# A change to a kernel

A Trainium2 kernel in raw Bass. Each change is traced through the code before it is run; then its result is given, and at the end why.

## The inputs

The reference program's inputs, by name, type and shape:

~~~text
x: float32 [8, 100, 1024]
ctx_2048: float32 [8, 722, 1024]
L0_attn_Wq: float32 [1024, 1024]
L0_attn_Wk: float32 [1024, 1024]
L0_attn_Wv: float32 [1024, 2048]
L0_attn_Wg: float32 [1024, 2048]
L0_attn_Wo: float32 [2048, 1024]
L0_attn_g_norm_weight: float32 [256]
L0_xattn_wq: float32 [1024, 2048]
L0_xattn_wk: float32 [1024, 512]
L0_xattn_wv: float32 [1024, 512]
L0_xattn_wo: float32 [2048, 1024]
L0_xattn_wk_ctx: float32 [1024, 512]
L0_xattn_wv_ctx: float32 [1024, 512]
L0_xattn_q_norm_w: float32 [128]
L0_xattn_k_norm_w: float32 [128]
L0_ffn_w_gate: float32 [4096, 1024]
L0_ffn_w_up: float32 [4096, 1024]
L0_ffn_w_down: float32 [1024, 4096]
~~~

## The kernel

This version passes the check below. Parts that the changes do not touch are left out, as marked.

~~~python
from contextlib import ExitStack
import numpy as np
import concourse.bass as bass
from concourse import mybir
F32 = mybir.dt.float32
F32R = mybir.dt.float32r
ALU = mybir.AluOpType
ACT = mybir.ActivationFunctionType
AX = mybir.AxisListType
ds = bass.ds
P = 128
B, T, D = 8, 100, 1024
# ... lines 13 to 16 left out
QH_N, KV_N, HD = 16, 4, 128
GRP = QH_N // KV_N
CTX = 722
KEYS = CTX + T
# ... lines 21 to 27 left out
RING = 4
KC = -(-KEYS // P)
LASTC = KEYS - (KC - 1) * P
# ... lines 31 to 34 left out
U_V = U_QK + QH_N + KV_N
# ... lines 36 to 62 left out
def unit_matmuls(c, pe, slot, bank, xh, xl, before=None, k_first=False):
# ... lines 64 to 93 left out
def phase_constants(c, nc):
    with nc.Block() as block:
# ... lines 96 to 100 left out
        def _(pool):
# ... lines 102 to 104 left out
            pool.memset(c.ONES_HD[:], 1.0 / HD)
            pool.memset(c.EPS5[:], 1e-5)
            pool.memset(c.EPS6[:], 1e-6)
def phase_context(c, nc):
    with ExitStack() as ctx:
        sb = lambda name, shape, dt=F32: ctx.enter_context(nc.sbuf_tensor(name, shape, dt))
        sem = lambda name: ctx.enter_context(nc.semaphore(name))
# ... lines 112 to 116 left out
        KS = room[:, at:at + 2 * KV_N * CA].rearrange("p (e v t) -> p e v t", e=2, v=KV_N)
# ... lines 118 to 123 left out
        VS = sb("VS", [P, 3, KV_N * HD])
        chunk_in, chunk_hi, chunk_lo = sem("chunk_in"), sem("chunk_hi"), sem("chunk_lo")
        k_raw, k_sq, k_sq_hi, k_sq_lo, k_var, k_ln, k_rs, k_out = (sem(n) for n in (
            "k_raw", "k_sq", "k_sq_hi", "k_sq_lo", "k_var", "k_ln", "k_rs", "k_out"))
        v_raw, v_out, v_stored = sem("v_raw"), sem("v_out"), sem("v_stored")
        k_stored = [sem("k_stored0"), sem("k_stored1")]
# ... lines 130 to 132 left out
        with nc.Block() as block:
# ... lines 134 to 144 left out
            def _(sp):
# ... lines 146 to 150 left out
                def store(b, e):
# ... lines 152 to 157 left out
                    for t in range(3):
                        rows = min(P, w - t * P)
                        dst = c.vscr[ds(b, 1), :, 0:rows, 3 * e + t, :]
                        sp.dma_start(dst.rearrange("a v p d -> p (a v) d"),
                                     VS[0:rows, t, :].rearrange("p (v d) -> p v d", v=KV_N)
# ... lines 163 to 188 left out
            def _(act):
# ... lines 190 to 196 left out
                def body(b, last):
                    for e in range(2):
                        w, n0 = width[e], 4 * e
                        for h in range(KV_N):
# ... lines 201 to 212 left out
                        for h in range(KV_N):
# ... lines 214 to 217 left out
                act.preload_act_table_set("natural_log_exp_and_others")
# ... lines 219 to 293 left out
            def _(pe):
# ... lines 295 to 325 left out
                with pe.Fori(0, B) as b:
                    for e in range(2):
                        pe.wait_ge(chunk_lo, 2 * b + (e + 2))
                        for h in range(KV_N):
# ... lines 330 to 337 left out
def phase_retention(c, nc):
    with ExitStack() as ctx:
        sb = lambda name, shape, dt=F32: ctx.enter_context(nc.sbuf_tensor(name, shape, dt))
        sem = lambda name: ctx.enter_context(nc.semaphore(name))
# ... lines 342 to 357 left out
        (x_hi, x_lo, turned, roped, qk_hi, qk_lo, v_hi, v_lo, s_raw, s_masked, s_hi, s_lo,
         gated, o_raw, o_sq, o_sq_sum, o_var, o_ln, o_rs, o_gated, o_normed, o_hi, o_lo, wo_raw,
         r_added, r_summed, mean) = (sem("r_" + n) for n in names)
# ... lines 361 to 373 left out
        with nc.Block() as block:
# ... lines 375 to 382 left out
            def _(act):
# ... lines 384 to 389 left out
                def head(i, first):
# ... lines 391 to 413 left out
                    act.preload_act_table_set("natural_log_exp_and_others")
# ... lines 415 to 620 left out
class LayerNorm:
    def __init__(self, c, nc, ctx, name, SQ, Y, Z):
        sem = lambda n: ctx.enter_context(nc.semaphore(name + n))
        self.c, self.SQ, self.Y, self.Z = c, SQ, Y, Z
        (self.centred, self.squared, self.sq_used, self.ln, self.rs, self.newton, self.normed,
         self.hi, self.lo) = (sem(n) for n in (
# ... lines 627 to 643 left out
    def scalar(self, act, split=True):
# ... lines 645 to 654 left out
        act.preload_act_table_set("natural_log_exp_and_others")
# ... lines 656 to 708 left out
def phase_result(c, nc):
    with ExitStack() as ctx:
        sb = lambda n, shape, dt=F32: ctx.enter_context(nc.sbuf_tensor("e_" + n, shape, dt))
        norm = LayerNorm(c, nc, ctx, "e_", sb("SQ", [P, 4, HALF]), sb("Y", [P, NT])[:],
                         sb("Z", [P, NT])[:])
        stored = ctx.enter_context(nc.semaphore("e_stored"))
        with nc.Block() as block:
# ... lines 716 to 728 left out
            def _(sp):
                for h in range(2):
                    for k in range(0, KT, 2):
                        sp.wait_ge(norm.normed, KT * h + k + 2)
                        cols = slice(h * HALF, (h + 1) * HALF)
                        sp.dma_start(c.out[:, k:k + 2, cols],
                                     c.R[:, k:k + 2, cols]).then_inc(stored, 16)
                sp.wait_ge(stored, 16 * KT)
def phase_heads(c, nc):
    HEADS = QH_N + KV_N
    TURNS = HEADS // 4
    with ExitStack() as ctx:
        sb = lambda n, shape, dt=F32: ctx.enter_context(nc.sbuf_tensor("h_" + n, shape, dt))
        sem = lambda n: ctx.enter_context(nc.semaphore("h_" + n))
# ... lines 743 to 746 left out
        squared, sq_hi, sq_lo, taken, var, ln, rs, roped, out = (sem(n) for n in (
# ... lines 748 to 777 left out
                        pe.wait_ge(c.w_lo, 4 * i + (U_QK + j + 1))
                        unit_matmuls(c, pe, j % 2, 2 * (j % 2), c.XH, c.XL,
                                     (lambda h, k: norm.wait_inputs(pe, h, k))
                                     if j == 0 else None)
                        if not (first and j == 0):
                            variance((j - 1) % 4, i if j > 0 else i - 1)
                turn(0, True)
                with pe.Fori(1, TURNS) as i:
                    turn(i, False)
                variance(3, TURNS - 1)
            @block.scalar
            def _(act):
                def root(j, i):
                    act.wait_ge(var, 4 * i + (j + 2))
                    act.wait_ge(out, 4 * i + (j + 1))
                    rsqrt_from(c, act, halves(RS[:, j % 2, :]), banks2(c, 4 + 2 * (j % 2)),
                               c.EPS6[:], ln, 4 * i + (j + 3)).then_inc(rs, 1)
                act.activation(ONE[:], c.ONES_HD[:], ACT.Copy)
                norm.scalar(act)
                def turn(i, first):
                    for j in range(4):
                        split_hi(c, act, U_QK + j + 2, i, 1)
                        act.wait_ge(sq_lo, 4 * i + (j + 1))
                        act.activation(halves(SQ[:]), banks2(c, 2 * (j % 2)),
                                       ACT.Square).then_inc(squared, 1)
                        act.wait_ge(squared, 4 * i + (j + 1))
                        act.wait_ge(var, 4 * i + (j + 1))
                        act.activation(SQH[:], SQ[:], ACT.Copy).then_inc(sq_hi, 1)
                        if not (first and j == 0):
                            root((j - 1) % 4, i if j > 0 else i - 1)
                turn(0, True)
                with act.Fori(1, TURNS) as i:
                    turn(i, False)
                root(3, TURNS - 1)
            @block.vector
            def _(dve):
                def finish(j, i):
                    dve.wait_ge(roped, 4 * i + (j + 1))
                    dve.wait_ge(rs, 4 * i + (j + 1))
                    dve.tensor_tensor(c.QX[:, ds(4 * NT * i + j * NT, NT)], T1[:, j % 2, :],
                                      RS[:, j % 2, :], ALU.mult).then_inc(out, 1)
                norm.vector(dve)
                def turn(i, first):
                    for j in range(4):
                        split_lo(c, dve, U_QK + j + 2, i, 1)
                        dve.wait_ge(squared, 4 * i + (j + 1))
                        for h in range(2):
                            bank = c.PS[:, 2 * (j % 2) + h, 0:HALF].rearrange(
                                "p (b t) -> p b t", t=T)
                            cols = slice(h * HALF, (h + 1) * HALF)
                            t1 = T1[:, j % 2, cols].rearrange("p (b t) -> p b t", t=T)
                            t2 = T2[:, cols].rearrange("p (b t) -> p b t", t=T)
                            dve.scalar_tensor_tensor(
                                out=t1, in0=bank, scalar=c.NW[:, ds(4 * i + j, 1)],
                                in1=c.COS[:].unsqueeze(1).broadcast_to([P, 4, T]), op0=ALU.mult,
                                op1=ALU.mult)
                            for lo in (0, 64):
                                hi = 64 - lo
                                ins = dve.scalar_tensor_tensor(
                                    out=t2[lo:lo + 64], in0=bank[hi:hi + 64],
                                    scalar=c.NW[lo:lo + 64, ds(4 * i + (HEADS + j), 1)],
                                    in1=c.SIN[lo:lo + 64].unsqueeze(1).broadcast_to([64, 4, T]),
                                    op0=ALU.mult, op1=ALU.mult)
                        ins.then_inc(taken, 1)
                        dve.wait_ge(taken, 4 * i + (j + 3))
                        dve.tensor_tensor(T1[:, j % 2, :], T1[:, j % 2, :], T2[:],
                                          ALU.add).then_inc(roped, 1)
                        dve.wait_ge(sq_hi, 4 * i + (j + 1))
                        dve.tensor_tensor(SQL[:], SQ[:], SQH[:].bitcast(F32),
                                          ALU.subtract).then_inc(sq_lo, 1)
                        if first and j == 0:
                            dve.wait_ge(roped, 1)
                        else:
                            finish((j - 1) % 4, i if j > 0 else i - 1)
                            dve.wait_ge(out, 4 * i + (j + 2))
                turn(0, True)
                with dve.Fori(1, TURNS) as i:
                    turn(i, False)
                finish(3, TURNS - 1)
def phase_self_kv(c, nc):
# ... lines 858 to 864 stand in the diff
                for v in range(KV_N):
                    sp.dma_start(c.kscr[:, v, :, CTX:KEYS].rearrange("b p t -> p b t"),
                                 c.QX[:, (QH_N + v) * NT:(QH_N + v + 1) * NT]
                                 .rearrange("p (b t) -> p b t", t=T)).then_inc(stored, 16)
                sp.wait_ge(stored, 16 * KV_N)
                sp.dma_start(c.KRAW[:], c.kscr[0, 0]).then_inc(c.k_in, 16)
                weight_stream(c, sp, U_V // 2 + 2, 1)
                for m in range(2):
                    sp.wait_ge(copied, m + 1)
                    for v in range(2):
                        for lo, hi, chunk, row in ((0, P - SELF_P, SELF_C, SELF_P),
                                                   (P - SELF_P, T, SELF_C + 1, 0)):
                            sp.dma_start(
# ... lines 878 to 884 stand in the diff
                    for s in range(2):
                        pe.wait_ge(c.w_lo, U_V + 2 * m + s + 1)
                        value_matmuls(c, pe, s, 4 * m)
            @block.scalar
            def _(act):
                for j in range(4):
                    split_hi(c, act, U_V + j + 2)
            @block.vector
            def _(dve):
                for m in range(2):
                    split_lo(c, dve, U_V + 2 * m + 2)
                    split_lo(c, dve, U_V + 2 * m + 3)
                    dve.wait_ge(c.unit_done, U_V + 2 * m + 2 - U_RET)
                    dve.tensor_copy(VT[:, m].rearrange("p (g b) n -> p g (b n)", b=2),
                                    c.PS[0:T, 4 * m:4 * m + 4, :]).then_inc(copied, 1)
def phase_attention(c, nc):
    with ExitStack() as ctx:
        sb = lambda n, shape, dt=F32: ctx.enter_context(nc.sbuf_tensor("a_" + n, shape, dt))
        sem = lambda n: ctx.enter_context(nc.semaphore("a_" + n))
        GT = GRP * T
        KRAW, VRAW = c.KRAW, sb("VRAW", [P, KC, HD])
        at = [0]
        def room(*shape):
            n = int(np.prod(shape))
            dims = "abc"[:len(shape)]
            views = [x[:].rearrange("p k t -> p (k t)")[:, at[0]:at[0] + n].rearrange(
                f"p ({' '.join(dims)}) -> p {' '.join(dims)}",
                **dict(zip(dims, shape))) for x in (c.XH, c.XL)]
            at[0] += n
            return views
        KHL = room(2, KEYS)
        VHL = room(2, KC * HD)
        EHL = room(KC, GT)
        QHL = [sb("QH", [P, 2, GT], F32R), sb("QL", [P, 2, GT], F32R)]
        E = sb("E", [P, RING, GT])
        MX = sb("MX", [T, 2])
        DG = sb("DG", [T, 2, GT], F32R)
        IV, CV = sb("IV", [P, GT]), sb("CV", [P, GT])
        MASK, ID4 = sb("MASK", [T, SELF_P + T], F32R), sb("ID4", [T, GT], F32R)
        NEG, ONE = sb("NEG", [T, P], F32R), sb("ONE", [P, P], F32R)
        k_in = c.k_in
        (v_in, tables, k_hi, k_lo, v_hi, v_lo, q_hi, q_lo, m_raw, maxed, diag, s_raw,
         exped, e_hi, e_lo, weighed, ln, inverted, newton, o_out, zeroed) = (sem(n) for n in (
             "v_in", "tables", "k_hi", "k_lo", "v_hi", "v_lo", "q_hi", "q_lo", "m_raw",
             "maxed", "diag", "s_raw", "exped", "e_hi", "e_lo", "weighed", "ln", "inverted",
             "newton", "o_out", "zeroed"))
        SCALE = float(HD) ** -0.5
        qx = c.QX[:].rearrange("p (h n) -> p h n", n=NT)
        rows = [P] * (KC - 1) + [LASTC]
        MAXIMA_AT = (1, 2, 4, 5)
        KEYS_AT, VALUES_AT = 0, 4
        OUTPUT_AT = 2
        def query_view(b, v):
            return qx[:, GRP * v:GRP * (v + 1), ds(b * T, T)]
        def heads(ap):
            return ap.rearrange("p (h t) -> p h t", h=GRP)
        def after(b, v, last):
            if v + 1 < KV_N:
                return b, v + 1
            return None if last else (b + 1, 0)
        def before(b, v, first):
            if v > 0:
                return b, v - 1
            return None if first else (b - 1, KV_N - 1)
        def chunk_no(b, v, k):
            return KV_N * KC * b, KC * v + k
        def every_batch(eng, body):
            body(0, True, False)
            with eng.Fori(1, B - 1) as b:
                body(b, False, False)
            body(B - 1, False, True)
        with nc.Block() as block:
            @block.gpsimd
            def _(pool):
                pool.memset(VRAW[:, KC - 1, :], 0.0).then_inc(zeroed, 1)
                pool.sem_inc(k_lo, 1)
                pool.sem_inc(v_lo, 1)
                pool.sem_inc(maxed, 2)
                pool.sem_inc(diag, 2)
                pool.sem_inc(exped, RING)
                pool.sem_inc(e_lo, RING)
                pool.sem_inc(weighed, KC)
                pool.sem_inc(o_out, 1)
                def values_lo(b, v):
                    pool.wait_ge(v_hi, 4 * b + (v + 1))
                    pool.tensor_tensor(VHL[1][:, v % 2, :], VRAW[:].rearrange("p k d -> p (k d)"),
                                       VHL[0][:, v % 2, :].bitcast(F32),
                                       ALU.subtract).then_inc(v_lo, 1)
                def diagonal(b, v, j):
                    pool.wait_ge(maxed, 16 * b + (4 * v + j + 3))
                    pool.tensor_tensor(DG[:, v % 2, j * T:(j + 1) * T], c.ID[0:T, 0:T],
                                       MX[:, j % 2:j % 2 + 1].broadcast_to([T, T]),
                                       ALU.mult).then_inc(diag, 1)
                def body(b, first, last):
                    for v in range(KV_N):
                        if (nxt := after(b, v, last)) is not None:
                            for j in range(GRP):
                                diagonal(*nxt, j)
                            values_lo(*nxt)
                for j in range(GRP):
                    diagonal(0, 0, j)
                values_lo(0, 0)
                every_batch(pool, body)
# ... lines 988 to 993 stand in the diff
                            sp.wait_ge(k_lo, 4 * b + (v + 1))
                            sp.dma_start(KRAW[:], c.kscr[ds(b, 1), v]
                                         .rearrange("a p t -> (a p) t")).then_inc(k_in, 16)
                        sp.wait_ge(v_lo, 4 * b + (v + 1))
                        sp.dma_start(VRAW[:, 0:KC - 1, :], c.vscr[ds(b, 1), v, :, 0:KC - 1, :]
                                     .rearrange("a p k d -> (a p) k d")).then_inc(v_in, 16)
                        sp.dma_start(VRAW[0:LASTC, KC - 1, :],
                                     c.vscr[ds(b, 1), v, 0:LASTC, KC - 1, :]
                                     .rearrange("a p d -> (a p) d")).then_inc(v_in, 16)
                every_batch(sp, body)
            @block.tensor
            def _(pe):
                def maxima_scores(b, v, j):
                    if j == 0:
                        pe.wait_ge(q_hi, 4 * b + (v + 1))
                    pe.wait_ge(maxed, 16 * b + (4 * v + j + 1))
                    q, s = QHL[0][:, v % 2, j * T:(j + 1) * T], 2 * (j % 2)
                    pe.matmul(c.PS[0:T, s, 0:KEY_A], q, KHL[0][:, v % 2, 0:KEY_A], start=True,
                              stop=True)
                    pe.matmul(c.PS[0:T, s + 1, 0:KEY_A], q, KHL[0][:, v % 2, KEYS - KEY_A:KEYS],
                              start=True, stop=False, skip_group_check=True)
                    pe.matmul(c.PS[0:T, s + 1, KEY_A - T:KEY_A], ID4[:, 0:T],
                              MASK[:, SELF_P:SELF_P + T], start=False, stop=True,
                              skip_group_check=True).then_inc(m_raw, 1)
                def scores(b, v, k):
                    n, at = chunk_no(b, v, k)
                    out = c.PS[0:rows[k], 4 + at % 2, 0:GT]
                    kh, kl = (x[:, v % 2, k * P:k * P + rows[k]] for x in KHL)
                    qh, ql = (x[:, v % 2, :] for x in QHL)
                    pe.wait_ge(exped, n + (at + 1 + RING - 2))
                    if k == 0:
                        pe.wait_ge(q_lo, 4 * b + (v + 1))
                    pe.matmul(out, kh, qh, start=True, stop=False)
                    pe.matmul(out, kh, ql, start=False, stop=False)
                    pe.matmul(out, kl, qh, start=False, stop=False)
                    if k >= SELF_C:
                        m0 = (k - SELF_C) * P
                        pe.matmul(out, MASK[:, m0:m0 + rows[k]], ID4[:], start=False, stop=False)
                    if k == 0:
                        pe.wait_ge(diag, 16 * b + (4 * v + 4 + 2))
                    pe.matmul(out, NEG[:, 0:rows[k]], DG[:, v % 2, :], start=False,
                              stop=True).then_inc(s_raw, 1)
                def weigh(b, v, k):
                    n, at = chunk_no(b, v, k)
                    pe.wait_ge(e_lo, n + (at + 1 + RING))
                    if k == 0:
                        pe.wait_ge(v_lo, 4 * b + (v + 2))
                        pe.wait_ge(o_out, 4 * b + (v + 1))
                    r = rows[k]
                    vh, vl = (x[0:r, v % 2, k * HD:(k + 1) * HD] for x in VHL)
                    eh, el = (x[0:r, k, :] for x in EHL)
                    out, total = c.PS[:, 6, 0:GT], c.PS[:, 7, 0:GT]
                    pe.matmul(out, vh, eh, start=(k == 0), stop=False)
                    pe.matmul(out, vh, el, start=False, stop=False)
                    pe.matmul(out, vl, eh, start=False, stop=(k == KC - 1))
                    pe.matmul(total, ONE[0:r, :], eh, start=(k == 0), stop=False)
                    pe.matmul(total, ONE[0:r, :], el, start=False,
                              stop=(k == KC - 1)).then_inc(weighed, 1)
                WEIGHED_OF_LAST = {0: (3, 4), 1: (5,), 2: (6,)}
                WEIGHED_OF_OWN = {5: (0, 1), 6: (2,)}
                def body(b, first, last):
                    for v in range(KV_N):
                        nxt, prev = after(b, v, last), before(b, v, first)
                        for k in range(KC):
                            scores(b, v, k)
                            for w in WEIGHED_OF_LAST.get(k, ()) if prev is not None else ():
                                weigh(*prev, w)
                            for w in WEIGHED_OF_OWN.get(k, ()):
                                weigh(b, v, w)
                            if k in MAXIMA_AT and nxt is not None:
                                maxima_scores(*nxt, MAXIMA_AT.index(k))
                pe.wait_ge(tables, 4)
                for j in range(GRP):
                    maxima_scores(0, 0, j)
                every_batch(pe, body)
                for k in range(3, KC):
                    weigh(B - 1, KV_N - 1, k)
            @block.scalar
            def _(act):
                def keys_hi(b, v):
                    act.wait_ge(k_in, 64 * b + 16 * (v + 1))
                    act.activation(KHL[0][:, v % 2, :], KRAW[:], ACT.Copy).then_inc(k_hi, 1)
                    act.activation(heads(QHL[0][:, v % 2, :]), query_view(b, v),
                                   ACT.Copy).then_inc(q_hi, 1)
                def values_hi(b, v):
                    act.wait_ge(v_in, 128 * b + 32 * (v + 1))
                    act.activation(VHL[0][:, v % 2, :], VRAW[:].rearrange("p k d -> p (k d)"),
                                   ACT.Copy).then_inc(v_hi, 1)
                def exponentials(b, v, k):
                    n, at = chunk_no(b, v, k)
                    r = rows[k]
                    act.wait_ge(s_raw, n + (at + 1))
                    act.wait_ge(e_lo, n + (at + 1))
                    act.activation(E[0:r, at % RING, :], c.PS[0:r, 4 + at % 2, 0:GT], ACT.Exp,
                                   scale=SCALE).then_inc(exped, 1)
                    act.wait_ge(exped, n + (at + 1 + RING))
                    act.wait_ge(weighed, n + (at + 1))
                    act.activation(EHL[0][0:r, k, :], E[0:r, at % RING, :],
                                   ACT.Copy).then_inc(e_hi, 1)
                def inverse(b, v):
                    act.wait_ge(weighed, 28 * b + (KC * v + 2 * KC))
                    act.wait_ge(o_out, 4 * b + (v + 1))
                    act.activation(IV[:], c.PS[:, 7, 0:GT], ACT.Ln).then_inc(ln, 1)
                    act.wait_ge(ln, 4 * b + (v + 1))
                    act.activation(IV[:], IV[:], ACT.Exp, scale=-1.0).then_inc(inverted, 1)
                def body(b, first, last):
                    for v in range(KV_N):
                        nxt, prev = after(b, v, last), before(b, v, first)
                        for k in range(KC):
                            if k == 0 and nxt is not None:
                                keys_hi(*nxt)
                            exponentials(b, v, k)
                            if k == 2 and prev is not None:
# ... lines 1107 to 1113 stand in the diff
                act.activation(NEG[:], c.ONES[0:T, :], ACT.Copy, scale=-1.0).then_inc(tables, 1)
                act.activation(ONE[:], c.ONES[:], ACT.Copy).then_inc(tables, 1)
                keys_hi(0, 0)
                values_hi(0, 0)
                every_batch(act, body)
                inverse(B - 1, KV_N - 1)
            @block.vector
            def _(dve):
                def keys_lo(b, v):
                    dve.wait_ge(k_hi, 4 * b + (v + 1))
                    dve.tensor_tensor(KHL[1][:, v % 2, :], KRAW[:],
                                      KHL[0][:, v % 2, :].bitcast(F32),
                                      ALU.subtract).then_inc(k_lo, 1)
                    dve.wait_ge(q_hi, 4 * b + (v + 1))
                    dve.tensor_tensor(heads(QHL[1][:, v % 2, :]), query_view(b, v),
                                      heads(QHL[0][:, v % 2, :].bitcast(F32)),
                                      ALU.subtract).then_inc(q_lo, 1)
                def maximum(b, v, j):
                    dve.wait_ge(m_raw, 16 * b + (4 * v + j + 1))
                    dve.wait_ge(diag, 16 * b + (4 * v + j + 1))
                    dve.tensor_reduce(MX[:, j % 2:j % 2 + 1], c.PS[0:T, 2 * (j % 2):2 * (j % 2) + 2, 0:KEY_A], AX.XY,
                                      ALU.max).then_inc(maxed, 1)
                def exponentials_lo(b, v, k):
                    n, at = chunk_no(b, v, k)
                    r = rows[k]
                    dve.wait_ge(e_hi, n + (at + 1))
                    dve.tensor_tensor(EHL[1][0:r, k, :], E[0:r, at % RING, :],
                                      EHL[0][0:r, k, :].bitcast(F32),
                                      ALU.subtract).then_inc(e_lo, 1)
                def output(b, v):
                    dve.wait_ge(inverted, 4 * b + (v + 1))
                    dve.tensor_tensor(CV[:], c.PS[:, 7, 0:GT], IV[:], ALU.mult).then_inc(newton, 1)
                    dve.wait_ge(newton, 8 * b + (2 * v + 1))
                    dve.scalar_tensor_tensor(out=CV[:], in0=CV[:], scalar=2.0, in1=IV[:],
                                             op0=ALU.subtract, op1=ALU.mult).then_inc(newton, 1)
                    dve.wait_ge(newton, 8 * b + (2 * v + 2))
                    dve.scalar_tensor_tensor(out=query_view(b, v), in0=heads(c.PS[:, 6, 0:GT]),
                                             scalar=-1.0, in1=heads(CV[:]), op0=ALU.mult,
                                             op1=ALU.mult).then_inc(o_out, 1)
                def body(b, first, last):
                    for v in range(KV_N):
                        nxt, prev = after(b, v, last), before(b, v, first)
                        for k in range(KC):
                            if k in MAXIMA_AT and nxt is not None:
                                maximum(*nxt, MAXIMA_AT.index(k))
                            if k == OUTPUT_AT and prev is not None:
                                output(*prev)
                            exponentials_lo(b, v, k)
                            if k == KEYS_AT and nxt is not None:
                                keys_lo(*nxt)
                keys_lo(0, 0)
                for j in range(GRP):
                    maximum(0, 0, j)
                every_batch(dve, body)
                output(B - 1, KV_N - 1)
def phase_attention_out(c, nc):
    with ExitStack() as ctx:
        sem = lambda n: ctx.enter_context(nc.semaphore("w_" + n))
        x_hi, x_lo, added, summed, mean = (sem(n) for n in (
            "x_hi", "x_lo", "added", "summed", "mean"))
        SUM = ctx.enter_context(nc.sbuf_tensor("w_SUM", [P, NT], F32))
        qx = c.QX[:].rearrange("p (h n) -> p h n", n=NT)
        with nc.Block() as block:
            @block.gpsimd
            def _(pool):
                pool.sem_inc(added, 4)
                pool.memset(SUM[:], 0.0).then_inc(summed, 1)
            @block.sync
            def _(sp):
                weight_stream(c, sp, U_WO // 2 + 2, 4)
            @block.tensor
            def _(pe):
                for g in range(2):
                    with pe.Fori(0, 2) as q:
                        for j in range(4):
                            pe.wait_ge(added, 4 * q + (8 * g + j + 1))
                            pe.wait_ge(c.w_lo, 4 * q + (U_WO + 8 * g + j + 1))
                            unit_matmuls(c, pe, j % 2, 2 * j, c.XH, c.XL,
                                         (lambda h, k: pe.wait_ge(x_lo, 8 * g + k + 1))
                                         if j == 0 else None, k_first=(j == 0))
# ... lines 1194 to 1227 left out
def phase_ffn(c, nc):
    PER = 24
    with ExitStack() as ctx:
        sb = lambda n, shape, dt=F32: ctx.enter_context(nc.sbuf_tensor("f_" + n, shape, dt))
        sem = lambda n: ctx.enter_context(nc.semaphore("f_" + n))
        HH, HL = sb("HH", [P, KT, NT], F32R), sb("HL", [P, KT, NT], F32R)
        G, HF = sb("G", [P, NT]), sb("HF", [P, NT])
        gated, freed, h_hi, h_lo, summed, mean = (sem(n) for n in (
# ... lines 1236 to 1276 left out
                                           ACT.Silu).then_inc(gated, 1)
                            split_ahead_hi(c, act, 2 * e + 1, t, m, 0)
                            act.wait_ge(freed, PER * t + 4 * m + (2 * e + 2 + 4))
                            act.activation(HH[:, 2 * m + e, :], HF[:],
                                           ACT.Copy).then_inc(h_hi, 1)
                    with act.Fori(0, 2) as m:
                        for j in range(4):
                            split_ahead_hi(c, act, j, t, m, 16)
            @block.vector
            def _(dve):
                def turn(t, last):
                    with dve.Fori(0, 4) as m:
                        for e in range(2):
                            split_ahead_lo(c, dve, 2 * e, t, m, 0)
                            split_ahead_lo(c, dve, 2 * e + 1, t, m, 0)
                            dve.wait_ge(gated, 8 * t + 2 * m + (e + 1))
                            dve.wait_ge(c.unit_done,
                                        PER * t + 4 * m + (U_FFN + 2 * e + 2 - U_RET))
                            dve.tensor_tensor(halves(HF[:]), banks2(c, 4 * e + 2),
                                              halves(G[:]), ALU.mult).then_inc(freed, 2)
                            dve.wait_ge(h_hi, 8 * t + 2 * m + (e + 1))
                            dve.tensor_tensor(
                                HL[:, ds(2 * m + e, 1), :].rearrange("p a t -> p (a t)"), HF[:],
                                HH[:, ds(2 * m + e, 1), :].rearrange("p a t -> p (a t)")
                                .bitcast(F32), ALU.subtract).then_inc(h_lo, 1)
                            dve.wait_ge(h_lo, 8 * t + 2 * m + (e + 1))
                    with dve.Fori(0, 2) as m:
                        for j in range(4):
                            split_ahead_lo(c, dve, j, t, m, 16)
                            dve.wait_ge(c.unit_done,
                                        PER * t + 4 * m + (U_FFN + 16 + j + 1 - U_RET))
                            r = c.R[:, ds(4 * m + j, 1), :].rearrange(
                                "p a (h t) -> p (a h) t", h=2)
                            dve.tensor_tensor(r, r, banks2(c, 2 * j),
                                              ALU.add).then_inc(freed, 1)
                            if last:
                                dve.wait_ge(freed, PER * t + 4 * m + (16 + j + 1 + 4))
                                dve.wait_ge(summed, 4 * m + (j + 1))
                                dve.tensor_tensor(
                                    SUM[:], SUM[:], c.R[:, ds(4 * m + j, 1), :]
                                    .rearrange("p a t -> p (a t)"), ALU.add).then_inc(summed, 1)
                norm.vector(dve)
                with dve.Fori(0, CHUNKS - 1) as t:
                    turn(t, False)
                turn(CHUNKS - 1, True)
def split_ahead_hi(c, act, j, t, m, off):
    u = U_FFN + off + j + 2
    act.wait_ge(c.raw[(u // 2) % 2], 96 * t + 16 * m + 16 * (u // 4 + 1))
    act.wait_ge(c.unit_done, 24 * t + 4 * m + (u - U_RET - 1))
    act.activation(c.WH[:, u % 2, :], raw_unit(c, u), ACT.Copy).then_inc(c.w_hi, 1)
def split_ahead_lo(c, dve, j, t, m, off):
    u = U_FFN + off + j + 2
    dve.wait_ge(c.w_hi, 24 * t + 4 * m + (u + 1))
    dve.tensor_tensor(c.WL[:, u % 2, :], raw_unit(c, u), c.WH[:, u % 2, :].bitcast(F32),
                      ALU.subtract).then_inc(c.w_lo, 1)
def decoder_layer(nc, c):
    with ExitStack() as ctx:
        sb = lambda n, shape, dt=F32: ctx.enter_context(nc.sbuf_tensor(n, shape, dt))
        sem = lambda n: ctx.enter_context(nc.semaphore(n))
        c.PS = ctx.enter_context(nc.psum_tensor("PS", [P, 8, 512], F32))
        c.RAW = sb("RAW", [P, 2, 2 * UNIT])
        c.WH, c.WL = sb("WH", [P, 2, UNIT], F32R), sb("WL", [P, 2, UNIT], F32R)
        c.COS, c.SIN = sb("COS", [P, T]), sb("SIN", [P, T])
        c.ID = sb("ID", [P, P])
        c.CMASK = sb("CMASK", [T, SELF_P + T])
        c.NW = sb("NW", [P, 2 * (QH_N + KV_N)])
        c.ONES_D, c.ONES_DV, c.ONES_HD = (sb(n, [P, P]) for n in ("ONES_D", "ONES_DV", "ONES_HD"))
        c.ONES = sb("ONES", [P, P])
        c.EPS5, c.EPS6 = sb("EPS5", [P, 1]), sb("EPS6", [P, 1])
        c.raw = [sem("raw0"), sem("raw1")]
        c.w_hi, c.w_lo, c.unit_done = sem("w_hi"), sem("w_lo"), sem("unit_done")
        c.const_in = sem("const_in")
        c.x_in = [sem(f"x_in{k}") for k in range(KT)]
        c.R = sb("R", [P, KT, NT])
        phase_constants(c, nc)
        phase_context(c, nc)
        c.XH, c.XL = sb("XH", [P, KT, NT], F32R), sb("XL", [P, KT, NT], F32R)
        phase_retention(c, nc)
        with ExitStack() as attention:
            c.QX = attention.enter_context(nc.sbuf_tensor("QX", [P, (QH_N + KV_N) * NT], F32))
# ... lines 1357 to 1362 stand in the diff
        phase_ffn(c, nc)
        phase_result(c, nc)
def _tables():
    inv = np.float32(1.0) / np.float32(10000.0) ** (np.arange(0, HD, 2, dtype=np.float32)
                                                    / np.float32(HD))
    angle = np.arange(T, dtype=np.float32)[:, None] * inv[None, :]
    cos, sin = np.cos(angle).T, np.sin(angle).T
    gamma = np.float32(1.0) - np.exp2(-5.0 - np.arange(RH, dtype=np.float32)).astype(np.float32)
    diff = np.arange(T)[None, :] - np.arange(T)[:, None]
    power = np.exp2(np.log2(gamma.astype(np.float64))[None, :, None]
                    * np.maximum(diff, 0)[:, None, :])
    decay = np.where(diff[:, None, :] >= 0, power * float(HD) ** -0.5, 0.0)
    future = np.arange(T)[None, :] > np.arange(T)[:, None]
    f = lambda a: np.ascontiguousarray(a, dtype=np.float32)
    return {"cos": f(np.concatenate([cos, cos])), "sin": f(np.concatenate([-sin, sin])),
            "decay": f(decay), "cmask": f(np.pad(np.where(future, -1e30, 0.0), ((0, 0), (SELF_P, 0)))), "ident": f(np.eye(P))}
def _unit(w, n0):
    return w[:, n0:n0 + P].reshape(KT, P, P).transpose(1, 0, 2).reshape(P, UNIT)
def _values(w, n0, n):
    return w[:, n0:n0 + n].reshape(KT, P, n).transpose(1, 0, 2).reshape(P, KT * n)
def _pack_weights(a):
    out = np.empty((PAIRS, P, 2 * UNIT), np.float32)
    at = [0]
    def put(*parts):
        for x in parts:
            for m in range(0, x.shape[1], UNIT):
                out[at[0] // 2, :, (at[0] % 2) * UNIT:(at[0] % 2 + 1) * UNIT] = x[:, m:m + UNIT]
                at[0] += 1
    put(*(_unit(a["L0_xattn_wk_ctx"], v * HD) for v in range(KV_N)))
    put(_values(a["L0_xattn_wv_ctx"], 0, KV_N * HD))
    for h in range(RH + 1):
        if h < RH:
            put(_unit(a["L0_attn_Wq"], h * P), _unit(a["L0_attn_Wk"], h * P))
        if h > 0:
            put(a["L0_attn_Wo"][(h - 1) * RDV:h * RDV].reshape(2, P, KT, P).transpose(1, 2, 0, 3)
                .reshape(P, 2 * UNIT))
        if h < RH:
            put(_values(a["L0_attn_Wv"], h * RDV, RDV))
            put(_unit(a["L0_attn_Wg"], h * RDV), _unit(a["L0_attn_Wg"], h * RDV + P))
    put(*(_unit(a["L0_xattn_wq"], h * HD) for h in range(QH_N)))
    put(*(_unit(a["L0_xattn_wk"], v * HD) for v in range(KV_N)))
    put(*(_values(a["L0_xattn_wv"], m * 2 * HD, 2 * HD) for m in range(2)))
    for g in range(2):
        put(*(_unit(a["L0_xattn_wo"][g * D:(g + 1) * D], n * P) for n in range(KT)))
    gate, up, down = (a[f"L0_ffn_w_{n}"].T for n in ("gate", "up", "down"))
    for t in range(CHUNKS):
        for k in range(KT):
            put(_unit(gate, t * D + k * P), _unit(up, t * D + k * P))
        put(*(_unit(down[t * D:(t + 1) * D], n * P) for n in range(KT)))
    return out
def kernel(**inputs):
    import concourse.bacc as bacc
    from concourse.bass_utils import run_bass_kernel_spmd
    a = {k: np.asarray(v) for k, v in inputs.items()}
    qw, kw = a["L0_xattn_q_norm_w"], a["L0_xattn_k_norm_w"]
    turn = lambda w: np.concatenate([w[HD // 2:], w[:HD // 2]])
    arrays = {
        "weights": _pack_weights(a),
        "x": np.ascontiguousarray(a["x"].reshape(NT, KT, P).transpose(2, 1, 0)),
        "context": np.ascontiguousarray(
            a["ctx_2048"].reshape(B, CTX, KT, P).transpose(0, 3, 2, 1)),
        "gnw": np.ascontiguousarray(a["L0_attn_g_norm_weight"].reshape(2, P).T),
        "nw": np.stack([qw] * QH_N + [kw] * KV_N + [turn(qw)] * QH_N + [turn(kw)] * KV_N, 1),
        **_tables(),
    }
    nc = bacc.Bacc("TRN2", target_bir_lowering=False, num_devices=1)
    c = Core()
    for name, array in arrays.items():
        handle = nc.dram_tensor(name + "_dram", array.shape, F32, kind="ExternalInput")
        c.__dict__[name] = handle.ap()
    c.out = nc.dram_tensor("out_dram", (P, KT, NT), F32, kind="ExternalOutput").ap()
    c.kscr = nc.dram_tensor("keys_scratch", (B, KV_N, P, KEYS), F32, kind="Internal").ap()
    c.vscr = nc.dram_tensor("values_scratch", (B, KV_N, P, KC, HD), F32, kind="Internal").ap()
    decoder_layer(nc, c)
    r = run_bass_kernel_spmd(nc, [{k + "_dram": v for k, v in arrays.items()}], core_ids=[0])
    return r.results[0]["out_dram"].transpose(2, 1, 0).reshape(B, T, D)
~~~

## The check

Each version is built for the chip and then run in the instruction-level simulator with its race detector on. The run must end, and the outputs must be finite and agree with the reference within bounds. A version can fail by a data race, a semaphore race, a deadlock, NaN or inf, wrong values, a read of memory that it has not written, or a refusal by the build. The simulator fills memory that was never written with NaN and refuses most reads of bytes that still belong to an earlier tile.

## Change 1, to the kernel above

~~~diff
--- before.py
+++ after.py
@@ -858,7 +858,7 @@
     with ExitStack() as ctx:
         sem = lambda n: ctx.enter_context(nc.semaphore("s_" + n))
         VT = ctx.enter_context(nc.sbuf_tensor("VT", [T, 2, B, 2 * HD], F32))
-        copied, stored = sem("copied"), sem("stored")
+        copied, stored = sem("copied"), c.kv_stored
         with nc.Block() as block:
             @block.sync
             def _(sp):
@@ -878,7 +878,6 @@
                                 c.vscr[:, 2 * m + v, row:row + hi - lo, chunk, :]
                                 .rearrange("b p d -> p b d"),
                                 VT[lo:hi, m, :, v * HD:(v + 1) * HD]).then_inc(stored, 16)
-                sp.wait_ge(stored, 16 * (KV_N + 8))
             @block.tensor
             def _(pe):
                 for m in range(2):
@@ -988,6 +987,7 @@
             @block.sync
             def _(sp):
                 sp.wait_ge(zeroed, 1)
+                sp.wait_ge(c.kv_stored, 16 * (KV_N + 8))
                 def body(b, first, last):
                     for v in range(KV_N):
                         if not (first and v == 0):
@@ -1107,7 +1107,6 @@
                                 inverse(*prev)
                             if k == VALUES_AT and nxt is not None:
                                 values_hi(*nxt)
-                act.preload_act_table_set("natural_log_exp_and_others")
                 act.activation(MASK[:], c.CMASK[:], ACT.Copy).then_inc(tables, 1)
                 act.activation(heads(ID4[:]), c.ID[0:T, 0:T].unsqueeze(1)
                                .broadcast_to([T, GRP, T]), ACT.Copy).then_inc(tables, 1)
@@ -1357,6 +1356,7 @@
             phase_heads(c, nc)
             c.KRAW = attention.enter_context(nc.sbuf_tensor("a_KRAW", [P, KEYS], F32))
             c.k_in = attention.enter_context(nc.semaphore("a_k_in"))
+            c.kv_stored = attention.enter_context(nc.semaphore("kv_stored"))
             phase_self_kv(c, nc)
             phase_attention(c, nc)
             phase_attention_out(c, nc)
~~~

### Trace

1. The hunks in order.
 - Hunk 1: `stored` in `phase_self_kv` becomes `c.kv_stored` instead of a local "s_stored".
 - Hunk 2: removes `sp.wait_ge(stored, 16 * (KV_N + 8))` at the end of that phase's sync program.
 - Hunk 3: adds `sp.wait_ge(c.kv_stored, 16 * (KV_N + 8))` to sync in `phase_attention`, after `sp.wait_ge(zeroed, 1)`.
 - Hunk 4: removes one `act.preload_act_table_set`.
 - Hunk 5: allocates `kv_stored` on the `attention` stack, before `phase_self_kv`.

2. Hunks 1 and 5, the semaphore and its counts. Four key stores add 64, met by `sp.wait_ge(stored, 16 * KV_N)`. The value stores run over m in 0..1, v in 0..1 and two row ranges, which is 8 DMAs and 128 more. All 8 are issued after the wait at 64, so no value increment can fill that wait. The final total is 192 = 16*(4+8), the number in hunk 3. The name is set before `phase_self_kv` uses it and lives through `phase_attention`. No semaphore race appears here.

3. Hunk 3, the DRAM side. Are the loads from `c.vscr` still behind the stores? The first value load, `sp.dma_start(VRAW[:, 0:KC - 1, :], ...)`, is on sync after the new wait for 192, and 192 means every store has landed. The first `c.kscr` load comes before the value stores and the others come later on the same queue; their stores were already met at 64. DRAM is ordered.

4. Hunk 2, the SBUF side. The removed wait also protected the source of the value stores, `VT`. `VT` is entered on the ExitStack of `phase_self_kv`, so its bytes return when that phase exits. Its size per partition is 2*8*256*4 = 16,384 bytes. The question is who next writes those bytes, and after which wait.

5. `phase_attention` allocates on the same stack level, in order: VRAW 7*128*4 = 3,584, QH 2*400*4 = 3,200, QL 3,200, E 4*400*4 = 6,400. `KRAW` is older and stays below. The four add up to 16,384, exactly the old `VT`. With release and reuse at the same base, VRAW is at 0..3,583, QH at 3,584..6,783, QL up to 9,983 and E up to 16,383.

6. First writer: `pool.memset(VRAW[:, KC - 1, :], 0.0)`, the first instruction of the Pool program. It covers bytes 3,072..3,583, which are `VT[:, 0, 3, 0:128]`: m=0, batch 3, v=0. The two stores for m=0, v=0 read these from partitions 0..99. Pool waits on nothing in this block before the memset. The new sync wait comes after `zeroed`, so it follows the memset rather than preceding it.

7. Could the block boundary close this? The unchanged `c.k_in` load already crosses from one block into the next with its wait on the far side, and other phases end with explicit store waits, such as `sp.wait_ge(stored, 16 * KT)`. The printed lines therefore treat the boundary as ordering engines, with DMA completion left to semaphores. The Trainium skill's DMA page says the completion semaphore is the ordering an author has, and that data is safe only at the full count. Sync having issued a store does not show that its reads are over.

8. Second writer: scalar `keys_hi(0, 0)` waits only `k_in` at 16, then writes QH via `act.activation(heads(QHL[0][:, v % 2, :]), ...)`. That is bytes 3,584..5,183, batches 3 to 5 of m=0. `k_in` is for the key load issued before the value stores, so it says nothing of them. Vector's QL writes follow `q_hi`, again without `kv_stored`. The first `E` write depends on scores and keys only, and falls in the m=1 half, whose stores are issued last.

9. Hunk 4. Copy is in every table set, by the skill's ScalarE page, and a compiler pass places a load before an activation that needs one. Exp and Ln may cost extra loads; values stay right.

10. Ranking. The counts, the DRAM order and the tables hold. The overlap of the value stores' reads of `VT` with the Pool memset, and next with the QH, QL and E writes, has no ordering edge on any schedule. If a write does land early, wrong values follow, but the race detector should object first. The remaining doubt is whether the allocator reuses those bytes. The forecast is a data race on the former `VT` bytes.

Verdict before the run: it fails with a data race (chance of passing: 6 in 100).

### Result

The version failed with a data race.

~~~text
RaceCondition: Single-core race (core 0)
WRITE(a_VRAW) without proper synchronization with prior op READ(VT) that updates kv_stored to 80, but this WRITE only waited on kv_stored >= 64. The prior op is SDMA packets on HWDGE queue of SP (qSPDynamicHW) engines 0,1 (#150 on engine 0).
Prior Instruction I-4040 :  SP DMACopy wait:S[s_copied]>=1 out=[dt.float32@values_scratch_set+74112:[[896, 46], [458752, 8], [1, 128]]] in=[dt.float32@VT_set:[[4096, 46], [256, 8], [1, 128]]] queue=qSPDynamicHW mode=Copy oob_is_err=True cce_op=AluOpType.bypass single_packet=False ant_dge_precooked=True  update:S[kv_stored]+=16
Current Instruction I-4485 :  PL Memset out=[dt.float32@a_VRAW_set+768:[[896, 128], [1, 128]]] mode=Const constant=0  update:S[a_zeroed]++1
~~~

## Trying a fix

Steps 6 and 8 found it: the Pool memset of a_VRAW, which knows only kv_stored >= 64, overwrites VT under the store that updates it to 80. Pool and scalar each need 192 before their first writes; vector's QL inherits it through q_hi.

~~~diff
--- before.py
+++ after.py
@@ -956,4 +956,5 @@
             @block.gpsimd
             def _(pool):
+                pool.wait_ge(c.kv_stored, 16 * (KV_N + 8))
                 pool.memset(VRAW[:, KC - 1, :], 0.0).then_inc(zeroed, 1)
                 pool.sem_inc(k_lo, 1)
@@ -1113,4 +1114,5 @@
                 act.activation(NEG[:], c.ONES[0:T, :], ACT.Copy, scale=-1.0).then_inc(tables, 1)
                 act.activation(ONE[:], c.ONES[:], ACT.Copy).then_inc(tables, 1)
+                act.wait_ge(c.kv_stored, 16 * (KV_N + 8))
                 keys_hi(0, 0)
                 values_hi(0, 0)
~~~

All 12 stores total 192, so Pool's memset and scalar's QH and E writes now follow every read of VT. Vector's QL write waits on q_hi, raised after scalar's wait. The sync loads also follow. No cycle arises, since every store is issued in the previous block, and no space is added. The MASK, ID4, NEG and ONE writes lie above the old VT. The removed table preload and an unseen allocation are the remaining risks, both small. Chance of passing: 91 in 100.

The patched version passed the check.

Pool's wait closes the reported overlap, and scalar's wait closes the QH and QL overlaps that the failing run did not name. The clean run bears this out; the patched version was not run on a chip. It cures the fault. "Pool and scalar each need 192 before their first writes" is too wide: scalar needs it only before QH. E already followed sync's wait through `values_hi(0, 0)`. Given up is overlap of the stores with Pool's increments and scalar's KHL write. Sync's own wait is now redundant.

## Why change 1 failed

The deciding rule: a compute engine may overwrite bytes that a DMA reads only when its write is ordered after that DMA's completion. Before the change, sync's wait at the end of `phase_self_kv` held the block open until the stores were done with `VT`. A chip can be harmed: the memset could put zeros into values still being stored (not run).

The trace in hindsight. The forecast was right. Steps 5 and 6 decided it.

Step 8 is false on E: "The first `E` write depends on scores and keys only". Scalar runs `values_hi(0, 0)` before `every_batch`, and its `v_in` wait at 32 needs loads issued after sync's wait for 192, so E was ordered. Step 10 repeats it: "E writes, has no ordering edge on any schedule".

The QH and QL part of step 8 holds for slot 0. The patched version orders the QH write by scalar's wait and the QL write through `q_hi`.

The failing run settles the doubt about reuse and supports step 7: Pool entered the block with 64 behind it, not 192.

To carry over. When a DMA-completion wait moves from the end of one phase into one engine's program in the next, list every tile placed over the DMA's released source buffer and check that each engine's first write there is ordered after the completion of the DMAs that read those bytes.
